# A change to a kernel

A Trainium2 kernel in raw Bass. Each change is traced through the code before it is run; then its result is given, and at the end why.

## The inputs

From the reference program:

~~~python
kernel_name = 'mk_prb_d1_jaxref_r4_50d9b7'
_drawn_inputs = setup_inputs
def setup_inputs(seed: int=0):
    np.random.seed(seed)
    _w = jnp.asarray
    def _L0_attn_setup():
        import jax, jax.numpy as jnp
        import numpy as np
        B, T, D = (8, 1024, 256)
        key = jax.random.key(seed)
        ks = jax.random.split(key, 7)
        s1 = 1.0 / np.sqrt(D)
        return {'x': jax.random.normal(ks[0], (B, T, D), dtype=jnp.float32), 'W1': jax.random.normal(ks[1], (D, D), dtype=jnp.float32) * s1, 'b1': jnp.zeros((D,), dtype=jnp.float32), 'w2': jax.random.normal(ks[2], (1, D), dtype=jnp.float32) * s1, 'b2': jnp.zeros((1,), dtype=jnp.float32), 'Wc': jax.random.normal(ks[3], (D, 2 * D), dtype=jnp.float32) * (1.0 / np.sqrt(2 * D)), 'bc': jnp.zeros((D,), dtype=jnp.float32)}
    _L0_attn_in = _L0_attn_setup()
    def _L0_ffn_setup():
        import jax, jax.numpy as jnp
        import numpy as np
        DIM = 256
        HIDDEN = 768
        SCALE = 1.0 / 127.0
        def _dequant(w_int, dtype):
            return w_int.astype(dtype) * jnp.asarray(SCALE, dtype)
        key = jax.random.key(seed)
        k_x, k_g, k_u, k_d = jax.random.split(key, 4)
        x = jax.random.normal(k_x, (4, 512, DIM), dtype=jnp.float32)
        w_gate = jax.random.randint(k_g, (HIDDEN, DIM), -127, 128, dtype=jnp.int32)
        w_up = jax.random.randint(k_u, (HIDDEN, DIM), -127, 128, dtype=jnp.int32)
        w_down = jax.random.randint(k_d, (DIM, HIDDEN), -127, 128, dtype=jnp.int32)
        return {'x': x, 'w_gate': w_gate, 'w_up': w_up, 'w_down': w_down}
    _L0_ffn_in = _L0_ffn_setup()
    _d = {'L0_attn_x': _L0_attn_in['x'], 'L0_attn_W1': _L0_attn_in['W1'], 'L0_attn_b1': _L0_attn_in['b1'], 'L0_attn_w2': _L0_attn_in['w2'], 'L0_attn_b2': _L0_attn_in['b2'], 'L0_attn_Wc': _L0_attn_in['Wc'], 'L0_attn_bc': _L0_attn_in['bc'], 'L0_ffn_w_gate': _L0_ffn_in['w_gate'], 'L0_ffn_w_up': _L0_ffn_in['w_up'], 'L0_ffn_w_down': _L0_ffn_in['w_down']}
    _x0 = _d['L0_attn_x']
    _d['L0_attn_x'] = jax.random.normal(jax.random.fold_in(jax.random.key(seed), 1), (2, 4096, 256), dtype=_x0.dtype)
    del _x0
    return _d
def setup_inputs(seed=0):
    import zlib
    import numpy as np
    out = dict(_drawn_inputs(seed))
    spreads = {'L0_attn_b1': (0.0, 0.1), 'L0_attn_bc': (0.0, 0.1)}
    factors = {}
    for name, (base, spread) in spreads.items():
        noise = np.random.default_rng([zlib.crc32(name.encode()), seed]).standard_normal(out[name].shape)
        drawn = base * np.exp(spread * noise) if base else spread * noise
        out[name] = jnp.asarray(drawn.astype(out[name].dtype))
    for name, factor in factors.items():
        out[name] = (out[name] * factor).astype(out[name].dtype)
    return out
~~~

## The kernel

This version passes the check below. Parts that the changes do not touch are left out, as marked.

~~~python
from contextlib import ExitStack
import numpy as np
import concourse.bass as bass
from concourse import mybir
F32 = mybir.dt.float32
F16 = mybir.dt.float16
BF16 = mybir.dt.bfloat16
I32 = mybir.dt.int32
ALU = mybir.AluOpType
ACT = mybir.ActivationFunctionType
AX = mybir.AxisListType
P = 128
SEQS, SEQ_LEN, D, HID = 2, 4096, 256, 768
TOKENS = SEQS * SEQ_LEN
BLK = 512
PAIR = 2 * P
NBLK = TOKENS // BLK
BLK_SEQ = SEQ_LEN // BLK
TILES = TOKENS // P
TILES_SEQ = SEQ_LEN // P
KD = D // P
KH = HID // P
EPS = 1e-5
INV127 = float(np.float32(1.0 / 127.0))
INT_LIMIT = 127.0
FLOAT_LIMIT = 8.0
X_UP = 1024.0
W_UP = 4096.0
H_UP = 0.5
BANKS = 8
TH_RING = 3
STAT_GROUPS = [[0], [1], [2], [3], [4], [5, 6], [7, 8], [9, 10], [11, 12], [13, 14, 15]]
def plan_order():
    def spread(into, what):
        mixed, n = [], 0
        for m, st in enumerate(into):
            mixed.append(st)
            while n < len(what) and (n + 1) * len(into) <= (m + 1) * len(what):
                mixed.append(what[n])
                n += 1
        return mixed + what[n:]
    def stats(g):
        return [("B", i) for i in STAT_GROUPS[g]] + [("T", g)] if g < len(STAT_GROUPS) else []
    def step(i, scored=True):
        steps = [("Lb", i, 0), ("St", i - 2, 0), ("La", i + 1, 0), ("Sv", i - 2, 0), ("S", i - 1, 0),
                 ("St", i - 2, 1), ("Lb", i, 1), ("Sv", i - 2, 1), ("La", i + 1, 1), ("S", i - 1, 1)]
        return [st for st in steps if (scored or st[0] not in ("St", "Sv")) and
                (st[0] != "Lb" or i < NBLK) and (st[0] != "La" or i + 1 < NBLK) and
                (st[0] not in ("St", "Sv") or i >= 3) and (st[0] != "S" or i >= 2)]
    def scores(i):
        return [("St", i, 0), ("St", i, 1), ("Sv", i, 0), ("Sv", i, 1)]
    def pool(c):
        steps = [("Nd", c - 1, 0), ("C", c - 2, 0), ("Nd", c - 1, 1), ("C", c - 2, 1), ("N0", c),
                 ("Nl", c - 1, 0), ("Nl", c - 1, 1), ("N", c, 0), ("Ct", c - 2, 0), ("N", c, 1), ("Ct", c - 2, 1)]
        return [st for st in steps if 0 <= st[1] < NBLK]
    fill = {k: [] for k in range(NBLK)}
    for k in range(8):
        a, b = 2 * k + 1, 2 * k + 2
        first = step(a, k <= FIRST_POOL)
        fill[k] += spread(first[:4], stats(k + 4) if k else []) + first[4:]
        fill[k] += spread(step(b), stats(4) if k == 0 else [])
        if k >= FIRST_POOL:
            fill[k] += scores(b - 1) + pool(k - FIRST_POOL)
    turns = [st for c in range(8 - FIRST_POOL, NBLK + 1) for st in pool(c)]
    fill[1] = [("Wl", 0)] + fill[1]
    for k in range(8, NBLK):
        fill[k] += turns[len(turns) * (k - 8) // 8:len(turns) * (k - 7) // 8]
    softmax = {}
    for seq, tiles in enumerate(((27, 29, 31, 33), (50, 52, 54, 56))):
        for m, tile in enumerate(tiles):
            softmax[tile] = (f"M{m}", seq)
    order = []
    for k in range(NBLK):
        rest = fill[k] + ([("C", k, 0), ("C", k, 1), ("Ct", k, 0), ("Ct", k, 1)] if k == NBLK - 1 else [])
        first = FIRST_FILL if k == 0 else 0
        for j in range(KH):
            order.append(("G", k, j))
            if k == 0 and j < FIRST_FILL:
                order += ([("Sv", 0, 0), ("Sv", 0, 1), ("La", 1, 0), ("La", 1, 1)], [("B", 3), ("T", 3)])[j]
            if j == 0 and k:
                order.append(("Gf", k - 1))
            if KH * k + j in softmax:
                order.append(softmax[KH * k + j])
            done = max(0, j - first)
            if j >= first:
                order += rest[len(rest) * done // (KH - first):len(rest) * (done + 1) // (KH - first)]
            if j == 1 and k:
                order += [("D", k - 1, 0), ("D", k - 1, 1)]
    last = NBLK - 1
    return order[:-4] + [("Gf", last)] + order[-4:] + [("D", last, 0), ("D", last, 1)]
FIRST_FILL = 2
FIRST_POOL = 5
POOL_NORM = range(3, NBLK)
ORDER = [("W", 0), ("Lb", 0, 0), ("Lb", 0, 1), ("B", 1), ("T", 1), ("S", 0, 0), ("B", 2), ("T", 2), ("S", 0, 1), ("St", 0, 0),
         ("St", 0, 1)] + plan_order()
def plan_banks():
    groups = []
    for st in ORDER:
        kind, i = st[0], st[1]
        if kind in ("Lb", "S", "D", "C", "M1", "M2", "M3"):
            groups.append(st)
        elif kind == "G":
            groups += [("Gg",) + st[1:], ("Gu",) + st[1:]]
        elif kind == "N0":
            groups += [("Ne", i), ("Nr", i)]
    return groups
GROUPS = plan_banks()
GROUP_NO = {g: n for n, g in enumerate(GROUPS)}
TANHS = [st for st in ORDER if st[0] in ("S", "C")]
TANH_NO = {g: n for n, g in enumerate(TANHS)}
def block_kernel(nc, x, w1, wc, wg, wu, wd, biases, w2b2_in, ident_in, tri_in, fold_in, out):
    with ExitStack() as ctx:
        def sb(name, shape, dt):
            return ctx.enter_context(nc.sbuf_tensor(name, shape, dt))
        def sem(name):
            return ctx.enter_context(nc.semaphore(name))
        bank = [ctx.enter_context(nc.psum_tensor(f"bank{n}", [P, BLK], F32)) for n in range(BANKS)]
        xres = sb("xres", [P, TILES, D], F32)
        xt = sb("xt", [P, KD * TOKENS], F32)
        xt32 = xt[:, :].rearrange("p (k t) -> p k t", k=KD)
        xt16 = xt[:, :].bitcast(F16).rearrange("p (s k t) -> p s k t", s=2, k=KD)
        WD_SHARE = KH * D * 2 // 3
        n_int, n_w1, n_wc = KH * D, KD * D, 2 * KD * D
        wide = sb("wide", [P, 3 * n_int + n_w1 + n_wc], F32)
        wg32, wu32, wd32 = (wide[:, n * n_int:(n + 1) * n_int] for n in range(3))
# ... lines 126 to 131 left out
        H_RING = 8
        h16 = wide[:, 0:H_RING * BLK].bitcast(F16).rearrange("p (s r t) -> p s r t", s=2, r=H_RING)
        h32 = wide[:, H_RING * BLK:(H_RING + 2) * BLK].rearrange("p (r t) -> p r t", r=2)
        H_RING_WIDE = 7
        hw = narrow[:, 0:H_RING_WIDE * 2 * BLK].bitcast(F32).rearrange("p (r t) -> p r t", r=H_RING_WIDE)
        xnat = sb("xnat", [P, 2, 2, D], F32)
        sg = sb("sg", [P, 2, BLK], F32)
        th = sb("th", [P, TH_RING, BLK], F32)
        erow = sb("erow", [P, BLK], F32)
        rrow = sb("rrow", [P, BLK], F32)
# ... lines 142 to 153 left out
        bias = sb("bias", [P, 2 * D], F32)
        stats = sb("stats", [P, 4, 6], F32)
        mv = sb("mv", [P, TILES, 2], F32)
        rstd = sb("rstd", [P, TILES], F32)
        newton = sb("newton", [P, TILES], F32)
        veps = sb("veps", [P, TILES], F32)
        seed = sb("seed", [P, TILES], I32)
        one = sb("one", [P, 1], F32)
        limit = sb("limit", [P, 1], F32)
        spare = sb("spare", [P, SEQS], F32)
        score = sb("score", [P, TILES], F32)
        ee = sb("ee", [P, TILES], F32)
        sm = sb("sm", [P, 8, TILES_SEQ + 1], F32)
        mxb = sb("mxb", [P, P], F32)
        parts = sb("parts", [P, 2, 3, TILES_SEQ], BF16)
        erT = sb("erT", [3 * TILES_SEQ, SEQS, 2, P], BF16)
        guard = sb("guard", [P, 9], F32)
        flag = sb("flag", [1, 1], I32)
        s_x = [sem(f"s_x{i}") for i in range(NBLK)]
        s_w1, s_wc, s_wg, s_wu, s_wd, s_cst = map(sem, ("s_w1", "s_wc", "s_wg", "s_wu", "s_wd", "s_cst"))
        s_bias = sem("s_bias")
        s_out = sem("s_out")
        v_set, v_ok, v_flag, v_bn, v_mv, v_rs, v_rs0, v_xn, v_xlo, v_sb, v_s, v_h, v_hlo, v_d, v_num, v_ctx, \
            v_yb, v_m, v_w = map(sem, ("v_set", "v_ok", "v_flag", "v_bn", "v_mv", "v_rs", "v_rs0", "v_xn",
                                       "v_xlo", "v_sb", "v_s", "v_h", "v_hlo", "v_d", "v_num", "v_ctx", "v_yb",
                                       "v_m", "v_w"))
        a_ok, a_x, a_s, a_sg, a_h, a_er, a_c, a_y, a_e, a_w = map(
            sem, ("a_ok", "a_x", "a_s", "a_sg", "a_h", "a_er", "a_c", "a_y", "a_e", "a_w"))
        p_ok, p_x, p_s, p_g, p_u, p_d, p_y, p_er, p_m = map(
            sem, ("p_ok", "p_x", "p_s", "p_g", "p_u", "p_d", "p_y", "p_er", "p_m"))
        g_xn, g_set, g_rs, g_x, g_ex, g_clo, g_y, g_w = map(sem, ("g_xn", "g_set", "g_rs", "g_x", "g_ex", "g_clo", "g_y", "g_w"))
        N_CONST = 4
        M_STEPS = 14
        M_MAX, M_NEG, M_DEN, M_PARTS, M_T = 3, 4, 7, 13, 14
        NEWTON, SEED_STEPS = 3, 3
        ROOT_STEPS = 1 + 4 * NEWTON
        MAGIC = float(0x5F3759DF)
        A_W, V_W, G_W = 3, 1, 2
        def half(t):
            return t.rearrange("p (a n) -> p a n", a=2)
        def tokens(i, pr):
            return slice(i * BLK + pr * PAIR, i * BLK + (pr + 1) * PAIR)
        block = ctx.enter_context(nc.Block())
        class Program:
            def __init__(self, wide_operands):
                self.wide = wide_operands
                if wide_operands:
                    self.passes = self.passes_int = [(0, 0)]
                    self.x_up = self.w_up = 1.0
                    self.silu_scale = self.up_scale = self.down_scale = 1.0
                    self.h_ring = H_RING_WIDE
                    self.weights_ready = {"G": [(a_w, A_W + 1), (v_w, V_W + 1)], "D": [(g_w, G_W + 1)]}
                else:
                    self.passes, self.passes_int = [(0, 0), (1, 0), (0, 1)], [(0, 0), (1, 0)]
                    self.x_up, self.w_up = X_UP, W_UP
# ... lines 209 to 211 left out
                    self.h_ring = H_RING
                    self.weights_ready = {"S": [(a_w, 1), (v_w, 1)], "G": [(a_w, 2), (g_w, 1)], "D": [(g_w, 2)],
                                          "C": [(a_w, 3), (v_w, 2)]}
                self.tanh_scale = 1.0 / (self.x_up * self.w_up)
            def xn(self, s, k, t):
                return xt32[:, k, t] if self.wide else xt16[:, s, k, t]
            def ctx(self, s, k, t):
                return c32[:, k, t] if self.wide else c16[:, s, k, t]
            def w1(self, s, k):
                return w1_32[:, k, :] if self.wide else w1_16[:, s, k, :]
            def wc(self, s, k):
                return wc_32[:, k, :] if self.wide else wc_16[:, s, k, :]
            def up(self, which, k, j):
                w = (wg32, wu32) if self.wide else (wg16, wu16)
                return w[which][:, k * HID + j * P:k * HID + (j + 1) * P]
            def down(self, k):
                return (wd32 if self.wide else wd16)[:, k * D:(k + 1) * D]
            def h(self, s, n, t):
                return hw[:, n % self.h_ring, t] if self.wide else h16[:, s, n % self.h_ring, t]
            def x_ready(self, i, pr):
                return (a_x if self.wide else v_xlo), 2 * i + pr + 1
            def h_ready(self, n):
                return (v_h if self.wide else v_hlo), n + 1
            def ctx_ready(self, i, k):
                return (a_c if self.wide else g_clo), KD * i + k + 1
            def freed(self, g):
                kind, i = g[0], g[1]
                if kind == "Lb":
                    return self.x_ready(i, g[2])
                if kind == "S":
                    return v_sb, 2 * i + g[2] + 1
                if kind == "Gg":
                    return a_sg, KH * i + g[2] + 1
                if kind == "Gu":
                    return v_h, KH * i + g[2] + 1
                if kind == "D":
                    return v_d, 2 * i + g[2] + 1
                if kind == "C":
                    return v_yb, 2 * i + g[2] + 1
                if kind == "Ne":
                    return a_er, 2 * i + 1
                if kind == "Nr":
                    return a_er, 2 * i + 2
                if kind == "M1":
                    return v_m, M_STEPS * i + M_NEG
                if kind == "M2":
                    return v_m, M_STEPS * i + M_DEN
                assert kind == "M3"
                return v_m, M_STEPS * i + M_T
        def tanh_freed(st):
            return (v_s if st[0] == "S" else g_y), 2 * st[1] + st[2] + 1
        def xn_ready(i, pr):
            on_pool = i in POOL_NORM
            before = sum((b in POOL_NORM) == on_pool for b in range(i))
            return g_xn if on_pool else v_xn, 2 * before + pr + 1
        def bank_of(g):
            return bank[GROUP_NO[g] % BANKS]
        def token_rows(a, i, pr=None):
            lo, n = (i * BLK, BLK) if pr is None else (tokens(i, pr).start, PAIR)
            return a[lo:lo + n, :].rearrange("(t p) d -> p t d", p=P)
        @block.sync
        def _(sp):
            def load_x(i):
                sp.dma_start(xres[:, 4 * i:4 * i + 4, :], token_rows(x, i)).then_inc(s_x[i], 16)
            def halves(w):
                return w.rearrange("(k p) n -> p k n", p=P)
            load_x(0)
            sp.dma_start(ident[:, :], ident_in).then_inc(s_cst, 16)
            sp.dma_start(tri[:, :], tri_in).then_inc(s_cst, 16)
            sp.dma_start(fold[:, :], fold_in).then_inc(s_cst, 16)
            sp.dma_start(w2b2[:, :], w2b2_in.partition_broadcast(P)).then_inc(s_cst, 16)
            sp.dma_start(half(wg32.bitcast(I32)), halves(wg)).then_inc(s_wg, 16)
            sp.dma_start(w1_32, halves(w1)).then_inc(s_w1, 16)
            sp.dma_start(half(wu32.bitcast(I32)), halves(wu)).then_inc(s_wu, 16)
            sp.dma_start(wc_32, halves(wc)).then_inc(s_wc, 16)
            sp.dma_start(wd32.bitcast(I32).rearrange("p (k n) -> p k n", k=KH), halves(wd)).then_inc(s_wd, 16)
            sp.dma_start(bias[:, :], biases.partition_broadcast(P)).then_inc(s_bias, 16)
            for i in range(1, NBLK):
                load_x(i)
            for i in range(NBLK):
                for pr in range(2):
                    sp.wait_ge(g_y if i < NBLK - 1 else v_d, 2 * i + pr + 1)
                    sp.dma_start(token_rows(out, i, pr),
                                 xres[:, 4 * i + 2 * pr:4 * i + 2 * pr + 2, :]).then_inc(s_out, 16)
            sp.wait_ge(s_out, 16 * 2 * NBLK)
        def turn(pe, i, pr):
            b = bank_of(("Lb", i, pr))
            pe.wait_ge(*xn_ready(i, pr))
            for k in range(KD):
                for t in range(2):
                    mm = pe.transpose(b[:, (2 * k + t) * P:(2 * k + t + 1) * P],
                                      xnat[:, pr, t, k * P:(k + 1) * P], ident[:, :])
            mm.then_inc(p_x, 1)
        def tensor_program(pe, pg):
            def open_bank(g):
                n = GROUP_NO[g]
                if n >= BANKS:
                    pe.wait_ge(*pg.freed(GROUPS[n - BANKS]))
                return bank[n % BANKS]
            def stage(st):
                kind, i = st[0], st[1]
                if kind == "Lb" and i:
                    open_bank(st)
                    turn(pe, i, st[2])
                elif kind == "S":
# ... lines 317 to 319 left out
                    for t in range(2):
# ... lines 321 to 323 left out
                        for n, (k, (sx, sw)) in enumerate(todo):
                            mm = pe.matmul(dst, pg.xn(sx, k, tok), pg.w1(sw, k),
                                           start=n == 0, stop=n == len(todo) - 1)
                    mm.then_inc(p_s, 1)
                elif kind == "G":
                    j = st[2]
                    tok = slice(i * BLK, (i + 1) * BLK)
                    for which, done in ((0, p_g), (1, p_u)):
                        b = open_bank((("Gg", "Gu")[which], i, j))
                        if j == 0 and which == 0:
                            pe.wait_ge(*pg.x_ready(i, 1))
                        todo = [(k, s) for k in range(KD) for s in pg.passes_int]
                        for n, (k, (sx, sw)) in enumerate(todo):
                            mm = pe.matmul(b[:, :], pg.up(which, k, j), pg.xn(sx, k, tok),
                                           start=n == 0, stop=n == len(todo) - 1)
                        mm.then_inc(done, 1)
                elif kind == "D":
                    pr = st[2]
                    b = open_bank(st)
                    pe.wait_ge(*pg.h_ready(KH * i + KH - 1))
                    for t in range(2):
                        tok = slice(pr * PAIR + t * P, pr * PAIR + (t + 1) * P)
# ... lines 346 to 350 left out
                elif kind == "N0":
                    seq, t0 = i // BLK_SEQ, (i % BLK_SEQ) * (BLK // P)
                    if i % BLK_SEQ == 0:
                        pe.wait_ge(v_m, M_STEPS * seq + M_T)
                    for q, name in enumerate(("Ne", "Nr")):
                        b = open_bank((name, i))
# ... lines 357 to 374 left out
                elif kind == "M1":
                    b = open_bank(st)
                    pe.wait_ge(v_m, M_STEPS * i + M_MAX)
                    pe.transpose(b[:, 0:P], mxb[:, :], ident[:, :]).then_inc(p_m, 1)
                elif kind == "M2":
# ... lines 380 to 383 left out
                    pe.matmul(b[:, TILES_SEQ:2 * TILES_SEQ], ones[:, :], e,
                              start=True, stop=True).then_inc(p_m, 1)
                elif kind == "M3":
                    b = open_bank(st)
                    pe.wait_ge(v_m, M_STEPS * i + M_PARTS)
                    bb = b[:, :].bitcast(BF16)
                    for q in range(2):
# ... lines 391 to 400 left out
        def scalar_program(act, pg):
            def h_hi(i, j):
                n = KH * i + j
                if n == 0:
                    act.wait_ge(v_w, V_W)
                    act.wait_ge(g_w, G_W)
                if n >= H_RING:
                    act.wait_ge(p_d, 2 * ((n - H_RING) // KH + 1))
                act.wait_ge(v_h, n + 1)
                act.activation(pg.h(0, n, slice(0, BLK)), h32[:, n % 2, :], ACT.Copy).then_inc(a_h, 1)
            def stage(st):
# ... lines 412 to 419 left out
                elif kind in ("St", "Ct"):
                    pr, t = st[2], th[:, TANH_NO[(kind[0],) + st[1:]] % TH_RING, :]
                    act.wait_ge(v_sb if kind == "St" else v_yb, 2 * i + pr + 1)
                    act.activation(t, t, ACT.Tanh).then_inc(a_s if kind == "St" else a_y, 1)
                elif kind == "G":
                    j = st[2]
# ... lines 426 to 435 left out
                elif kind == "N0":
                    if i:
                        act.wait_ge(g_ex, KD * i)
                    act.wait_ge(p_er, 2 * i + 1)
                    act.activation(erow[:, :], bank_of(("Ne", i))[:, :], ACT.Copy).then_inc(a_er, 1)
# ... lines 441 to 450 left out
                elif kind == "M1":
                    act.wait_ge(v_m, M_STEPS * i + M_NEG)
                    act.activation(ee[:, i * TILES_SEQ:(i + 1) * TILES_SEQ], sm[:, 0, 0:TILES_SEQ],
                                   ACT.Exp, bias=sm[:, 7, 1:2]).then_inc(a_e, 1)
# ... lines 455 to 457 left out
        def vector_stats(dve, i):
            dve.wait_ge(s_x[i], 16)
            if i:
                dve.wait_ge(v_mv, i)
            for t in range(4):
                ins = dve.bn_stats(stats[:, t, :], xres[:, 4 * i + t, :])
            ins.then_inc(v_bn, 1)
            dve.wait_ge(v_bn, i + 1)
            for t in range(4):
                ins = dve.bn_aggr(mv[:, 4 * i + t, :], stats[:, t, :])
            ins.then_inc(v_mv, 1)
        def columns(g):
            return slice(4 * STAT_GROUPS[g][0], 4 * STAT_GROUPS[g][-1] + 4)
        def root_seed(dve, g):
            t, n = columns(g), [SEED_STEPS * g]
            def step(ins):
                n[0] += 1
                ins.then_inc(v_rs, 1)
                dve.wait_ge(v_rs, n[0])
            dve.wait_ge(v_mv, STAT_GROUPS[g][-1] + 1)
            step(dve.tensor_scalar(veps[:, t], mv[:, t, 1], EPS, None, ALU.add))
            step(dve.tensor_scalar(seed[:, t], veps[:, t].bitcast(I32), 1, None, ALU.logical_shift_right))
            step(dve.tensor_scalar(rstd[:, t].bitcast(I32), seed[:, t], -1.0, MAGIC, ALU.mult, ALU.add))
        def root_newton(eng, s, g, done):
            t, n = columns(g), [done]
            def step(ins):
                n[0] += 1
                ins.then_inc(s, 1)
                eng.wait_ge(s, n[0])
            eng.wait_ge(v_rs, SEED_STEPS * (g + 1))
            step(eng.tensor_scalar(veps[:, t], veps[:, t], -0.5, 0.0, ALU.mult, ALU.add))
            for _ in range(NEWTON):
# ... lines 490 to 493 left out
        def root_ready(i):
            g = next(g for g, blocks in enumerate(STAT_GROUPS) if i in blocks)
            return (v_rs0, ROOT_STEPS) if g == 0 else (g_rs, ROOT_STEPS * g)
        def normalise(eng, i, pr):
            n = 2 * i + pr
            if n >= 2:
                eng.wait_ge(p_x, n - 1)
            if pr == 0:
                eng.wait_ge(*root_ready(i))
            for t in range(2):
                c = 4 * i + 2 * pr + t
                ins = eng.tensor_scalar(xnat[:, pr, t, :], xres[:, c, :], mv[:, c, 0:1], rstd[:, c:c + 1],
                                        ALU.subtract, ALU.mult)
            ins.then_inc(xn_ready(i, pr)[0], 1)
        def vector_program(dve, pg):
            def h_lo(i, j):
                n = KH * i + j
                dve.wait_ge(a_h, n + 1)
                dve.tensor_tensor(pg.h(1, n, slice(0, BLK)), h32[:, n % 2, :], pg.h(0, n, slice(0, BLK)),
                                  ALU.subtract).then_inc(v_hlo, 1)
            def softmax_start(b):
                def step(ins, n):
                    ins.then_inc(v_m, 1)
                    dve.wait_ge(v_m, M_STEPS * b + n)
                dve.wait_ge(v_s, 2 * BLK_SEQ * (b + 1))
                if b:
                    dve.wait_ge(a_e, b)
                step(dve.tensor_scalar(sm[:, 0, 0:TILES_SEQ], score[:, b * TILES_SEQ:(b + 1) * TILES_SEQ],
                                       b2b, None, ALU.add), 1)
                step(dve.tensor_reduce(sm[:, 7, 0:1], sm[:, 0, 0:TILES_SEQ], AX.X, ALU.max), 2)
                step(dve.tensor_copy(mxb[:, :], sm[:, 7, 0:1].to_broadcast([P, P])), 3)
            def softmax_max(b):
                dve.wait_ge(p_m, 3 * b + 1)
                dve.tensor_reduce(sm[:, 7, 1:2], bank_of(("M1", b))[:, 0:P], AX.X, ALU.max,
                                  negate=True).then_inc(v_m, 1)
            def softmax_sums(b):
                n = [M_STEPS * b + M_NEG]
                def step(ins):
                    n[0] += 1
                    ins.then_inc(v_m, 1)
                    dve.wait_ge(v_m, n[0])
                m = bank_of(("M2", b))
                before, den, r1, r2 = (sm[:, q, :] for q in range(1, 5))
                ts = slice(0, TILES_SEQ)
                dve.wait_ge(p_m, 3 * b + 2)
                dve.memset(before[:, 0:1], 0.0).then_inc(v_m, 1)
                n[0] += 1
                step(dve.tensor_tensor_scan(before[:, 1:TILES_SEQ + 1],
# ... lines 542 to 547 left out
                for part in range(3):
                    dve.tensor_copy(parts[:, 0, part, :], rest[0])
                    ins = dve.tensor_copy(parts[:, 1, part, :], rest[1])
                    if part == 2:
                        ins.then_inc(v_m, 1)
                        break
                    step(ins)
# ... lines 555 to 557 left out
            def softmax_rows(b):
                dve.wait_ge(p_m, 3 * b + 3)
                m = bank_of(("M3", b))[:, :].bitcast(BF16)
                dve.tensor_copy(erT[:, b, :, :], half(m[0:3 * TILES_SEQ, 0:2 * P])).then_inc(v_m, 1)
            def stage(st):
                kind, i = st[0], st[1]
                if kind == "W" and pg.wide:
                    dve.wait_ge(g_w, 1)
                    dve.tensor_scalar(wu32, wu32.bitcast(I32), INV127, None, ALU.mult).then_inc(v_w, 1)
                elif kind == "Wl" and not pg.wide:
                    dve.wait_ge(a_w, 3)
                    dve.scalar_tensor_tensor(out=wc_16[:, 1, :, :], in0=wc_32, scalar=W_UP,
                                             in1=wc_16[:, 0, :, :], op0=ALU.mult,
                                             op1=ALU.subtract).then_inc(v_w, 1)
                elif kind == "B":
                    vector_stats(dve, i)
# ... lines 574 to 583 left out
                elif kind in ("S", "C"):
# ... lines 585 to 587 left out
                    if n >= TH_RING:
                        dve.wait_ge(*tanh_freed(TANHS[n - TH_RING]))
                    dve.wait_ge((p_s, p_y)[which], 2 * i + pr + 1)
                    row = bias[:, which * D:(which + 1) * D].rearrange("p (t d) -> p t d", t=1)
                    dve.scalar_tensor_tensor(out=half(th[:, n % TH_RING, :]), in0=half(bank_of(st)[:, :]),
                                             scalar=pg.tanh_scale, in1=row.to_broadcast([P, 2, D]),
                                             op0=ALU.mult, op1=ALU.add).then_inc((v_sb, v_yb)[which], 1)
                elif kind == "Sv":
                    pr, n = st[2], TANH_NO[("S",) + st[1:]]
                    dve.wait_ge(a_s, 2 * i + pr + 1)
                    for t in range(2):
                        c = 4 * i + 2 * pr + t
                        h = th[:, n % TH_RING, t * D:(t + 1) * D]
                        ins = dve.tensor_tensor_reduce(h, h, w2b, 1.0, 0.0, ALU.mult, ALU.add,
                                                       score[:, c:c + 1])
                    ins.then_inc(v_s, 1)
                elif kind == "G":
                    j = st[2]
                    n = KH * i + j
                    if pg.wide:
                        if n == 0:
                            dve.wait_ge(a_w, A_W)
                            dve.wait_ge(g_w, G_W)
                        if n >= H_RING_WIDE:
                            dve.wait_ge(p_d, 2 * ((n - H_RING_WIDE) // KH + 1))
                        dst = pg.h(0, n, slice(0, BLK))
                    else:
                        if n == 0:
                            dve.wait_ge(a_w, A_W)
                            dve.wait_ge(g_w, G_W)
                            dve.wait_ge(v_w, V_W)
                        if n >= 2:
                            dve.wait_ge(v_hlo, n - 1)
                        dst = h32[:, n % 2, :]
                    dve.wait_ge(a_sg, n + 1)
                    dve.wait_ge(p_u, n + 1)
                    dve.scalar_tensor_tensor(out=dst, in0=bank_of(("Gu", i, j))[:, :], scalar=pg.up_scale,
                                             in1=sg[:, n % 2, :], op0=ALU.mult, op1=ALU.mult).then_inc(v_h, 1)
                    if j and not pg.wide:
                        h_lo(i, j - 1)
                elif kind == "Gf" and not pg.wide:
                    h_lo(i, KH - 1)
                elif kind == "D":
                    pr = st[2]
                    dve.wait_ge(p_d, 2 * i + pr + 1)
                    if i == NBLK - 1:
                        dve.wait_ge(g_y, 2 * i + pr + 1)
                    t = xres[:, 4 * i + 2 * pr:4 * i + 2 * pr + 2, :].rearrange("p t d -> p (t d)")
                    dve.scalar_tensor_tensor(out=t, in0=bank_of(st)[:, :], scalar=pg.down_scale, in1=t,
                                             op0=ALU.mult, op1=ALU.add).then_inc(v_d, 1)
                elif kind == "Nd":
                    k = st[2]
                    n = KD * i + k + 1
                    dve.wait_ge(g_ex, n)
                    t = ex[:, i % 2, k, :]
                    first = i % BLK_SEQ == 0
                    if not first:
                        dve.wait_ge(v_num, 2 * (n - KD))
                    dve.tensor_tensor_scan(t, ones[:, 0:1].to_broadcast([P, BLK]), t,
                                           0.0 if first else carry[:, k:k + 1],
                                           ALU.mult, ALU.add).then_inc(v_num, 1)
                    dve.wait_ge(v_num, 2 * n - 1)
                    dve.tensor_copy(carry[:, k:k + 1], t[:, BLK - 1:BLK]).then_inc(v_num, 1)
                    dve.wait_ge(v_num, 2 * n)
                    dve.wait_ge(a_er, 2 * i + 2)
                    dve.tensor_tensor(t, t, rrow[:, :], ALU.mult).then_inc(v_ctx, 1)
                elif kind == "M0":
                    softmax_start(i)
                elif kind == "M1":
                    softmax_max(i)
                elif kind == "M2":
                    softmax_sums(i)
                elif kind == "M3":
                    softmax_rows(i)
            for st in ORDER:
                stage(st)
        def pool_program(pool, pg):
            if pg.wide:
                pool.tensor_scalar(wd32, wd32.bitcast(I32), INV127, 0.0, ALU.mult, ALU.add).then_inc(g_w, 1)
            for st in ORDER:
                if st[0] == "T":
                    root_newton(pool, g_rs, st[1], ROOT_STEPS * (st[1] - 1))
                elif st[0] == "La" and st[1] in POOL_NORM:
                    normalise(pool, st[1], st[2])
                elif st[0] == "Nl" and not pg.wide:
                    _, i, k = st
                    pool.wait_ge(a_c, KD * i + k + 1)
                    pool.tensor_tensor(c16[:, 1, k, :], ex[:, i % 2, k, :], c16[:, 0, k, :],
                                       ALU.subtract).then_inc(g_clo, 1)
                elif st[0] == "Ct":
                    _, i, pr = st
                    pool.wait_ge(a_y, 2 * i + pr + 1)
                    if i < NBLK - 1:
                        pool.wait_ge(v_d, 2 * i + pr + 1)
                    t = xres[:, 4 * i + 2 * pr:4 * i + 2 * pr + 2, :].rearrange("p t d -> p (t d)")
                    pool.tensor_tensor(t, t, th[:, TANH_NO[("C", i, pr)] % TH_RING, :], ALU.add).then_inc(g_y, 1)
                if st[0] != "N":
                    continue
                _, i, k = st
                n = KD * i + k + 1
                tok = slice(i * BLK, (i + 1) * BLK)
                pool.wait_ge(*pg.x_ready(i, 1))
                dst = ex[:, i % 2, k, :]
                if i >= 2:
                    pool.wait_ge(*pg.ctx_ready(i - 2, k))
                if pg.wide:
                    src = xt32[:, k, tok]
                else:
                    pool.tensor_tensor(dst, xt16[:, 0, k, tok], xt16[:, 1, k, tok],
                                       ALU.add).then_inc(g_x, 1)
                    pool.wait_ge(g_x, n)
                    src = dst
                pool.wait_ge(a_er, 2 * i + 1)
                pool.tensor_tensor(dst, src, erow[:, :], ALU.mult).then_inc(g_ex, 1)
        def branch(eng, program, who):
            eng.wait_ge(v_flag, 1)
            narrow_ok = who.value_load(flag[0:1, 0:1], min_val=0, max_val=1)
            with who.If(narrow_ok == 1):
                program(eng, Program(False))
            with who.Else():
                program(eng, Program(True))
        def check_reduce(dve, n, w, axis):
            return dve.tensor_reduce(guard[:, n:n + 1], w, axis, ALU.max, apply_absolute_value=True)
        @block.scalar
        def _(act):
            def excess(w, n):
                beyond = ex[:, 0, :, :].rearrange("p k t -> p (k t)").bitcast(BF16)[:, 0:w.shape[1]]
                for side, sign in enumerate((1.0, -1.0)):
                    if n + side > 2:
                        act.wait_ge(a_ok, n + side - 2)
                    act.activation(beyond, w.bitcast(I32), ACT.Relu, bias=limit[:, 0:1], scale=sign,
                                   accum_out=guard[:, n + side:n + side + 1]).then_inc(a_ok, 1)
            act.wait_ge(v_set, 1)
            act.activation(spare[:, 0:1], one[:, :], ACT.Silu)
            act.wait_ge(s_wg, 16)
# ... lines 723 to 732 left out
        def _(pe):
            pe.wait_ge(g_set, 1)
            turn(pe, 0, 0)
            turn(pe, 0, 1)
            pe.wait_ge(v_ok, 1)
            pe.matmul(bank[BANKS - 1][:, 0:1], ones[:, :], guard[:, 8:9], start=True, stop=True).then_inc(p_ok, 1)
            branch(pe, tensor_program, nc.tensor)
        @block.gpsimd
        def _(pool):
            pool.wait_ge(s_cst, 16 * N_CONST)
            pool.tensor_copy(ident_b[:, :], ident[:, :]).then_inc(g_set, 1)
            for weight, copy, loaded in ((wu32, wu16, s_wu), (wd32, wd16, s_wd)):
                pool.wait_ge(loaded, 16)
                pool.tensor_scalar(copy, weight.bitcast(I32), 1.0, 0.0, ALU.mult, ALU.add).then_inc(g_w, 1)
            branch(pool, pool_program, nc.gpsimd)
        @block.vector
        def _(dve):
            dve.memset(limit[:, :], -INT_LIMIT)
            dve.memset(one[:, :], 1.0).then_inc(v_set, 1)
            dve.memset(ones[:, :], 1.0).then_inc(v_set, 1)
            n = [2]
            def step(ins):
                n[0] += 1
                ins.then_inc(v_set, 1)
                dve.wait_ge(v_set, n[0])
            vector_stats(dve, 0)
            root_seed(dve, 0)
# ... lines 760 to 773 left out
            step(dve.tensor_scalar(guard[:, 2:6], guard[:, 2:6], 0.0, None, ALU.is_le))
            dve.tensor_reduce(guard[:, 8:9], guard[:, 0:8], AX.X, ALU.min).then_inc(v_ok, 1)
            dve.wait_ge(a_w, 1)
            dve.scalar_tensor_tensor(out=w1_16[:, 1, :, :], in0=w1_32, scalar=W_UP, in1=w1_16[:, 0, :, :],
                                     op0=ALU.mult, op1=ALU.subtract).then_inc(v_w, 1)
            dve.wait_ge(g_set, 1)
            dve.wait_ge(p_ok, 1)
            dve.tensor_scalar(flag[:, :], bank[BANKS - 1][0:1, 0:1], P - 0.5, None, ALU.is_gt).then_inc(v_flag, 1)
            branch(dve, vector_program, nc.vector)
def kernel(**inputs):
# ... lines 784 to 803 left out
    args = [nc.dram_tensor("in_" + name, v.shape, mybir.dt.from_np(v.dtype), kind="ExternalInput").ap()
            for name, v in arrays.items()]
    out = nc.dram_tensor("out_y", (TOKENS, D), F32, kind="ExternalOutput").ap()
# ... lines 807 to 810 left out
~~~

## The check

Each version is built for the chip and then run in the instruction-level simulator with its race detector on. The run must end, and the outputs must be finite and agree with the reference within bounds. A version can fail by a data race, a semaphore race, a deadlock, NaN or inf, wrong values, a read of memory that it has not written, or a refusal by the build. The simulator fills memory that was never written with NaN and refuses most reads of bytes that still belong to an earlier tile. The race detector takes semaphore waits and drains, with what follows from them, as order. Queue order serves between TensorE's matmuls and transposes, except in the row-tile case below; on another engine it does not order a compute instruction's write after an earlier compute instruction's read, whatever the distance. It also counts as data races, when nothing orders them, two engines on one PSUM bank and 32-partition quadrant, reads included; two matmuls from different row tiles of one tiling mode into one bank and quadrant; and two Pool instructions in which different Q7 cores both read or both write the same 16 partitions, the cores being counted from each operand's start partition. A wait on an engine's compute instruction covers its earlier compute instructions. Most reads of SBUF or PSUM bytes last written under another tensor's name are refused, padding included.

## Change 1, to the kernel above

~~~diff
--- before.py
+++ after.py
@@ -89,7 +89,7 @@
     last = NBLK - 1
     return order[:-4] + [("Gf", last)] + order[-4:] + [("D", last, 0), ("D", last, 1)]
 FIRST_FILL = 2
-FIRST_POOL = 5
+FIRST_POOL = 8
 POOL_NORM = range(3, NBLK)
 ORDER = [("W", 0), ("Lb", 0, 0), ("Lb", 0, 1), ("B", 1), ("T", 1), ("S", 0, 0), ("B", 2), ("T", 2), ("S", 0, 1), ("St", 0, 0),
          ("St", 0, 1)] + plan_order()
~~~

### Trace

1. The diff has one hunk. `FIRST_POOL = 5` becomes `FIRST_POOL = 8`. `plan_order` uses the name three times: `step(a, k <= FIRST_POOL)`, `if k >= FIRST_POOL`, and `range(8 - FIRST_POOL, NBLK + 1)`. Through ORDER it reaches GROUPS (the bank of every group), TANHS (the `th` slots) and the tensor, scalar, vector and pool programs. No buffer or shape changes.

2. Third use: does the context work still appear in full? The range was 3..16 and is now 0..16, so `turns` holds pool(0)..pool(16). Each block owns 11 steps (Nd 2, C 2, N0 1, Nl 2, N 2, Ct 2). C and Ct of block 15 would need c=17, and they are added at k=15 by the `rest` line. That gives 16*11-4 = 172 steps, shared over k=8..15. Nothing in this family is lost or doubled.

3. Second use: `for k in range(8)` gives k at most 7, so `k >= 8` never holds. Both `scores(b - 1)` and `pool(k - FIRST_POOL)` are now dead in this loop. The pool part moved to `turns` (step 2). Who replaces the scores?

4. Before the change: k=5 gives step(11) with St/Sv 9, step(12) with 10, then scores(11). k=6 gives step(13, False) with none, step(14) with 12, then scores(13). k=7 gives step(15, False) with none, step(16) with 14, then scores(15). Blocks 9..15 each appear once.

5. After the change `scored` is True for all k. k=0: step(1) has none and step(2) has none, because of `i >= 3`; block 0 gets its St from ORDER's prefix and its Sv from the FIRST_FILL line. k=1: step(3) gives 1, step(4) gives 2. k=4: step(9) gives 7, step(10) gives 8. k=6: step(13) gives 11, step(14) gives 12. k=7: step(15) gives 13, step(16) gives 14. `step` scores i-2, and its largest i is 16, so block 15 gets no St and no Sv. S for block 15 remains, from step(16).

6. Count v_s. Its printed increment is in the "Sv" stage, `ins.then_inc(v_s, 1)`, once per (i, pr). Blocks 0..14 give 30. `softmax_start(b)` has `dve.wait_ge(v_s, 2 * BLK_SEQ * (b + 1))`, which is 16 for b=0 and 32 for b=1. Parts of `stage` are left out, but the wait in `tanh_freed`, `2 * st[1] + st[2] + 1`, fixes v_s as one per half block, so 32 belongs to Sv(15,1).

7. Is b=0 still met? M0 of sequence 0 sits at tile 27, k=4, j=3. It needs blocks 0..7. Block 7 comes in the first half of fill[4], and the scheduling of k=4 is unchanged because both constants exceed 4. This wait is met as before.

8. M0 of sequence 1 is at tile 50, k=8, j=2. fill[8] holds 172//8 = 21 steps: pool(0) has 3, pool(1) 7, pool(2) 11. They go out as 3 after j=0 and 4 after j=1; the M0 step precedes rest[7:10]. All Sv steps are in k at most 7, so VectorE has passed them and v_s stands at 30. VectorE waits for 32, and it is itself the only incrementer, with no Sv later in ORDER. The wait never ends.

9. Does an earlier stall or bank fault come first? S(15,0) is tanh 30 and waits for tanh 27, S(13,1), at v_s >= 28, whose Sv is in step(15). S(15,1) is 31 and waits for S(14,0) at 29, whose Sv(14,0) stands earlier in step(16). Both pass. Bank reuse follows `pg.freed(GROUPS[n - BANKS])`, computed from the new GROUPS, and every consumer calls `bank_of` on the same table, so reassigned banks stay guarded.

10. A second place blocks as well. C(0,1) becomes tanh 33 and waits for `tanh_freed(TANHS[30])`, S(15,0), at v_s >= 31. It lies after tile 50, so VectorE never reaches it.

11. Does the other branch escape? `Program(True)` walks the same ORDER and `softmax_start` has no `pg.wide` test. Once VectorE stops, G's `v_h`, D's `v_d` and M1's `v_m` stop; TensorE, Pool and the output DMAs on sync then starve. Storage aliasing of c16 lies in left-out lines, so it is not judged.

12. Forecast: the missing scores of block 15 leave v_s at 30 against a wait for 32, on every schedule and in both branches. This ranks above any possible race, and the score columns never written are not reached by a read. The run hangs in tile 50.

Verdict before the run: it deadlocks (chance of passing: 2 in 100).

### Result

The version deadlocked.

~~~text
DeadlockException: Deadlock detected!
simulate(): machine quiescent with 46 timeline(s) still parked — deadlock:
  core 0 I-3491: parked on SemWait { wait: SyncWait { sync_type: semaphore, id: 141, ant_name: Some("v_m"), wait_mode: sem_ge_imm, wait_value: Some(17), wait_reg: None }, receive_overhead_ns: 29 }
  core 0 I-3510: par
~~~

## Trying a fix

Steps 5, 6 and 8 found this fault: block 15 loses its scores. `v_m` >= 17 is `M_STEPS * 1 + M_MAX`, TensorE's wait in M1 of sequence 1, starved by VectorE's `v_s` wait for 32. The message is cut at I-3510. The scores must return before tile 50.

~~~diff
--- before.py
+++ after.py
@@ -60,5 +60,5 @@
         fill[k] += spread(first[:4], stats(k + 4) if k else []) + first[4:]
         fill[k] += spread(step(b), stats(4) if k == 0 else [])
-        if k >= FIRST_POOL:
+        if k >= min(FIRST_POOL, 7):
             fill[k] += scores(b - 1) + pool(k - FIRST_POOL)
     turns = [st for c in range(8 - FIRST_POOL, NBLK + 1) for st in pool(c)]
~~~

At k=7 `scores(15)` follows S(15,1), so `v_s` reaches 32 before M0 at tile 50. `pool(-1)` comes out empty through its filter, so context work still starts at k=8 and nothing is doubled. Tanh 30 and 31 are then freed for C(0,1) and C(1,0). N0 of block 8 falls in k=11, after M3 at tile 56. The denser context steps rest partly on left-out lines, which leaves a modest risk. Chance of passing: 90 in 100.

The patched version passed the check.

The run confirms that the patch removes the deadlock; the patched version was not run on a chip. The patch cures the fault: the missing St and Sv steps of block 15 are emitted again at k=7. No order beyond those steps is added and nothing of the change is given up, since context work still starts at k=8.

## Why change 1 failed

The deciding rule comes from the code: a wait for a count that no remaining instruction can reach never ends. Before the change `FIRST_POOL` was 5, so `if k >= FIRST_POOL` held at k=7 and `scores(15)` was emitted in that pass. A chip would likely hang too (not run); the Trainium skill's page on debugging hangs lists unsatisfiable semaphore waits as a cause.

The trace in hindsight. The forecast of a deadlock was right. Steps 5, 6 and 8 decided it, and they hold on recount.

Step 1 is false: "uses the name three times" omits `pool(k - FIRST_POOL)`. The name stands four times in `plan_order`, and step 3 treats the omitted one.

The second block in step 10 does not arise in the patched version, where Sv(15,0), which brings `v_s` to 31, is emitted in k=7, ahead of C(0,1). Step 6 noted that parts of `stage` are left out; the printed "Sv" branch and `tanh_freed` support its count, and the passing run agrees with it.

To carry over. When a constant shifts a generated schedule, list which blocks each kind of step still covers under every guard that uses it, and compare the count of each semaphore wait with the increments that can still run before it.
